# Second-layernorm transposes moved from the tensor engine to DMA transposes on the sync queue, with the residual load and spill order, the gate/up start and the down-projection start retimed

A Trainium2 kernel in raw Bass for eight cores, reviewed for correctness before it was run.

## The reference

~~~python
import numpy as np
import jax
import jax.numpy as jnp
def _softmax(x, axis=-1):
    return jax.nn.softmax(x, axis=axis)
def _gelu(x):
    return jax.nn.gelu(x, approximate=True)
def _silu(x):
    return jax.nn.silu(x)
def _sigmoid(x):
    return jax.nn.sigmoid(x)
def _layernorm(x, axis=-1, eps=1e-5):
    m = jnp.mean(x, axis=axis, keepdims=True)
    v = jnp.var(x, axis=axis, keepdims=True)
    return (x - m) / jnp.sqrt(v + eps)
def _scatter_add(tgt, idx, src, axis=0):
    return tgt.at[idx].add(src)
def _segment_sum(src, seg, n):
    return jax.ops.segment_sum(src, seg, n)
kernel_name = 'mk_seq_preln_d1_jaxref_2048_e87a02'
def setup_inputs(seed: int = 0):
    np.random.seed(seed)
    _w = jnp.asarray
    def _L0_attn_setup():
        import jax, jax.numpy as jnp
        import numpy as np
        H, DH, DR = (16, 128, 64)
        DN = DH - DR
        EPS = 1e-06
        def rmsnorm(x, w):
            return x * jax.lax.rsqrt(jnp.mean(x * x, axis=-1, keepdims=True) + EPS) * w
        def apply_rope(x, f):
            B, S, Hh, dr = x.shape
            xp = x.reshape(B, S, Hh, dr // 2, 2)
            x0, x1 = (xp[..., 0], xp[..., 1])
            cos, sin = (f[..., 0], f[..., 1])
            r0 = x0 * cos - x1 * sin
            r1 = x0 * sin + x1 * cos
            return jnp.stack([r0, r1], axis=-1).reshape(B, S, Hh, dr)
        key = jax.random.key(seed)
        ks = jax.random.split(key, 6)
        B, S, D, DL = (2, 2048, 2048, 512)
        x = jax.random.normal(ks[0], (B, S, D), jnp.float32)
        pos = jnp.arange(S, dtype=jnp.float32)[:, None]
        inv = 1.0 / 10000.0 ** (jnp.arange(0, DR, 2, dtype=jnp.float32) / DR)
        theta = pos * inv
        freqs = jnp.stack([jnp.cos(theta), jnp.sin(theta)], axis=-1)
        sc = lambda k, sh: jax.random.normal(k, sh, jnp.float32) * 0.02
        wq_w = sc(ks[1], (H * DH, D))
        wq_b = jnp.zeros((H * DH,), jnp.float32)
        wkv_a_w = sc(ks[2], (DL, D))
        wkv_b_w = sc(ks[3], (2 * H * DH, DL))
        norm_w = jnp.ones((DL,), jnp.float32)
        out_w = sc(ks[4], (D, H * DH))
        out_b = jnp.zeros((D,), jnp.float32)
        return dict(x=x, freqs=freqs, wq_w=wq_w, wq_b=wq_b, wkv_a_w=wkv_a_w, wkv_b_w=wkv_b_w, norm_w=norm_w, out_w=out_w, out_b=out_b)
    _L0_attn_in = _L0_attn_setup()
    def _L0_ffn_setup():
        import jax, jax.numpy as jnp
        import numpy as np
        B, S, H, I = (1, 64, 2048, 6144)
        def _quantized_matmul(x, w, scale):
            wq = w.astype(jnp.float8_e4m3fn).astype(x.dtype)
            y = jnp.einsum('bsi,io->bso', x, wq)
            return y * scale
        key = jax.random.key(seed)
        ks = jax.random.split(key, 7)
        return {'x': jax.random.normal(ks[0], (B, S, H), dtype=jnp.float32), 'gate_w': jax.random.normal(ks[1], (H, I), dtype=jnp.float32) * 0.02, 'up_w': jax.random.normal(ks[2], (H, I), dtype=jnp.float32) * 0.02, 'down_w': jax.random.normal(ks[3], (I, H), dtype=jnp.float32) * 0.02, 'gate_scale': jax.random.uniform(ks[4], (I,), dtype=jnp.float32, minval=0.5, maxval=1.5), 'up_scale': jax.random.uniform(ks[5], (I,), dtype=jnp.float32, minval=0.5, maxval=1.5), 'down_scale': jax.random.uniform(ks[6], (H,), dtype=jnp.float32, minval=0.5, maxval=1.5)}
    _L0_ffn_in = _L0_ffn_setup()
    _d = {
        "L0_attn_x": _L0_attn_in["x"],
        "L0_attn_freqs": _L0_attn_in["freqs"],
        "L0_attn_wq_w": _L0_attn_in["wq_w"],
        "L0_attn_wq_b": _L0_attn_in["wq_b"],
        "L0_attn_wkv_a_w": _L0_attn_in["wkv_a_w"],
        "L0_attn_wkv_b_w": _L0_attn_in["wkv_b_w"],
        "L0_attn_norm_w": _L0_attn_in["norm_w"],
        "L0_attn_out_w": _L0_attn_in["out_w"],
        "L0_attn_out_b": _L0_attn_in["out_b"],
        "L0_ffn_gate_w": _L0_ffn_in["gate_w"],
        "L0_ffn_up_w": _L0_ffn_in["up_w"],
        "L0_ffn_down_w": _L0_ffn_in["down_w"],
        "L0_ffn_gate_scale": _L0_ffn_in["gate_scale"],
        "L0_ffn_up_scale": _L0_ffn_in["up_scale"],
        "L0_ffn_down_scale": _L0_ffn_in["down_scale"],
    }
    _x0 = _d["L0_attn_x"]
    _d["L0_attn_x"] = jax.random.normal(jax.random.fold_in(jax.random.key(seed), 1), (4, 2048, 2048), dtype=_x0.dtype)
    del _x0
    return _d
def reference(L0_attn_x, L0_attn_freqs, L0_attn_wq_w, L0_attn_wq_b, L0_attn_wkv_a_w, L0_attn_wkv_b_w, L0_attn_norm_w, L0_attn_out_w, L0_attn_out_b, L0_ffn_gate_w, L0_ffn_up_w, L0_ffn_down_w, L0_ffn_gate_scale, L0_ffn_up_scale, L0_ffn_down_scale):
    def _L0_attn_ref(x, freqs, wq_w, wq_b, wkv_a_w, wkv_b_w, norm_w, out_w, out_b):
        import jax, jax.numpy as jnp
        import numpy as np
        H, DH, DR = (16, 128, 64)
        DN = DH - DR
        EPS = 1e-06
        def rmsnorm(x, w):
            return x * jax.lax.rsqrt(jnp.mean(x * x, axis=-1, keepdims=True) + EPS) * w
        def apply_rope(x, f):
            B, S, Hh, dr = x.shape
            xp = x.reshape(B, S, Hh, dr // 2, 2)
            x0, x1 = (xp[..., 0], xp[..., 1])
            cos, sin = (f[..., 0], f[..., 1])
            r0 = x0 * cos - x1 * sin
            r1 = x0 * sin + x1 * cos
            return jnp.stack([r0, r1], axis=-1).reshape(B, S, Hh, dr)
        B, S, D = x.shape
        lat = rmsnorm(x @ wkv_a_w.T, norm_w)
        kv = lat @ wkv_b_w.T
        q = (x @ wq_w.T + wq_b).reshape(B, S, H, DH)
        q = jnp.concatenate([q[..., :DN], apply_rope(q[..., DN:], freqs[:H])], axis=-1)
        k, v = jnp.split(kv, 2, axis=-1)
        k = k.reshape(B, S, H, DH)
        v = v.reshape(B, S, H, DH)
        k = jnp.concatenate([k[..., :DN], apply_rope(k[..., DN:], freqs[:H])], axis=-1)
        scale = 1.0 / jnp.sqrt(jnp.float32(DH))
        scores = jnp.einsum('bqhd,bkhd->bhqk', q, k) * scale
        mask = jnp.tril(jnp.ones((S, S), dtype=bool))
        scores = jnp.where(mask, scores, jnp.float32(-jnp.inf))
        attn = jax.nn.softmax(scores, axis=-1)
        o = jnp.einsum('bhqk,bkhd->bqhd', attn, v).reshape(B, S, H * DH)
        return o @ out_w.T + out_b
    def _L0_ffn_ref(x, gate_w, up_w, down_w, gate_scale, up_scale, down_scale):
        import jax, jax.numpy as jnp
        import numpy as np
        B, S, H, I = (1, 64, 2048, 6144)
        def _quantized_matmul(x, w, scale):
            wq = w.astype(jnp.float8_e4m3fn).astype(x.dtype)
            y = jnp.einsum('bsi,io->bso', x, wq)
            return y * scale
        gate = jax.nn.silu(_quantized_matmul(x, gate_w, gate_scale))
        up = _quantized_matmul(x, up_w, up_scale)
        fuse = gate * up
        return _quantized_matmul(fuse, down_w, down_scale)
    x = L0_attn_x
    x = x + _L0_attn_ref(_layernorm(x, axis=-1), L0_attn_freqs, L0_attn_wq_w, L0_attn_wq_b, L0_attn_wkv_a_w, L0_attn_wkv_b_w, L0_attn_norm_w, L0_attn_out_w, L0_attn_out_b)
    x = x + _L0_ffn_ref(_layernorm(x, axis=-1), L0_ffn_gate_w, L0_ffn_up_w, L0_ffn_down_w, L0_ffn_gate_scale, L0_ffn_up_scale, L0_ffn_down_scale)
    return x
~~~

## The kernel before

This version passed the check below.

Parts that the change does not touch are left out, as marked.

~~~python
import numpy as np
import ml_dtypes
import contextlib
import concourse.bass as bass
import concourse.mybir as mybir
from concourse.bass_utils import run_bass_kernel_spmd
from concourse.alu_op_type import AluOpType as Op
F32 = mybir.dt.float32
BF16 = mybir.dt.bfloat16
FP8 = mybir.dt.float8e4
I32 = mybir.dt.int32
AFT = mybir.ActivationFunctionType
AX = mybir.AxisListType
bfd = ml_dtypes.bfloat16
SS = 1.0 / float(np.sqrt(128.0))
SQRT_MAGIC = 0x1FBD1DF5
VW = 130
A_SPLIT = [5, 5, 6, 5, 5, 6]
def head_plan(h):
    steps = [[] for _ in range(12)]
    ends = [[] for _ in range(12)]
    def put(s, job, lo=0, n=None):
# ... lines 23 to 61 left out
UNITS = {"Q": 16, "K": 4, "V": 4, "N": 3, "X": 1, "Y": 1, "O": 4, "P": 16}
KIND_COUNT = {
# ... lines 64 to 72 left out
}
def count(job):
    return KIND_COUNT[job[0]](*job[1:])
def build_nc():
    nc = bass.Bass("TRN2", target_bir_lowering=False)
    def din(name, shape, dt=F32):
        return nc.dram_tensor(name, shape, dt, kind="ExternalInput")
# ... lines 80 to 94 left out
    out_d = nc.dram_tensor("out", [1024, 2048], F32, kind="ExternalOutput")
    res_d = nc.dram_tensor("res_scr", [1024, 2048], F32, kind="Internal")
    es = contextlib.ExitStack()
    sem = lambda n: es.enter_context(nc.semaphore(n))
    A = bass.AP
# ... lines 100 to 124 left out
    XQT = at("XQT", 16384, BF16, o_xqt)
    OT = at("OT", 16384, BF16, o_ot)
    LATT = at("LATT", 8192, BF16, o_latt)
    VB = [at("VBa", 8320, BF16, o_vb0), at("VBb", 8320, BF16, o_vb1)]
    KB = [at("KBa", 2048, BF16, o_kb), at("KBb", 2048, BF16, o_kb + 4096)]
    QB = [at("QBa", 1024, BF16, o_qb), at("QBb", 1024, BF16, o_qb + 2048)]
    WQ = [at(f"WQ{i}", 2048, BF16, o_wq + 4096 * i) for i in range(3)]
    WK = [at(f"WK{i}", 512, BF16, o_wk + 1024 * i) for i in range(2)]
    WV = [at(f"WV{i}", 2048, BF16, o_wv + 4096 * i) for i in range(2)]
    KSQ = at("KSQ", 2048, BF16, o_ksq)
    QSQ = at("QSQ", 1024, BF16, o_qsq)
    ON = [at("ONa", 512, BF16, o_on), at("ONb", 512, BF16, o_on + 1024)]
    P = [at(f"P{i}", 1024, BF16, o_p + 2048 * i) for i in range(4)]
    X = [at(f"X{i}", 2048, F32, o_ot + 8192 * i) for i in range(4)]
    XOT = [[at("XOTa", 4096, BF16, o_wq + 4096), at("XOTb", 4096, BF16, o_vb0 + 8320)],
           [at("XOTc", 4096, BF16, o_vb1), at("XOTd", 4096, BF16, o_vb1 + 8192)]]
    WKVA = [at(f"WKVA{i}", 2048, BF16, o_wolo + 4096 * i) for i in range(4)]
    WST = [at(f"WST{i}", 2048, F32, (o_vb0, o_vb1)[i // 2] + 8192 * (i % 2)) for i in range(4)]
    LATU = [at("LATUa", 2048, F32, o_wolo + 16384), at("LATUb", 2048, F32, o_bc)]
    LSQ = at("LSQ", 2048, BF16, o_wolo + 24576)
    DIAG = at("DIAG", 512, F32, o_wolo + 28672)
    XH = [at(f"XH{i}", 2048, BF16, o_ksq + 4096 * i) for i in range(4)]
    WO = ([at(f"WO{i}", 2048, BF16, o_wolo + 4096 * i) for i in range(8)]
          + [at(f"WO{8 + i}", 2048, BF16, o_vb0 + 4096 * i) for i in range(4)]
          + [at(f"WO{12 + i}", 2048, BF16, o_latt + 4096 * i) for i in range(4)])
    RES = [at("RES0", 2048, F32, o_wq), at("RES1", 2048, F32, o_wq + 8192), at("RES2", 2048, F32, o_kb),
           at("RES3", 2048, F32, o_ksq)]
    XH2 = [at("XHa", 2048, BF16, o_p), at("XHb", 2048, BF16, o_p + 4096)]
    X2T = at("X2T", 16384, BF16, o_xqt)
    W8 = [at(f"W8{i}", 4096, FP8, o_vb1 + 4096 * i) for i in range(4)]
    FUSE = at("FUSE", 49152, BF16, o_ot)
    SIL = [at(f"SIL{i}", 512, BF16, o_qb + 1024 * i) for i in range(3)]
    WD = [at("WDa", 24576, FP8, o_kb), at("WDb", 24576, FP8, o_xqt)]
    RB = [at(f"RB{i}", 512, F32, o_ksq + 2048 * i) for i in range(4)]
    OB = [at(f"OB{i}", 512, F32, o_ksq + 8192 + 2048 * i) for i in range(3)]
    OUTB = at("OUTB", 2048, F32, o_bc)
    DSC = at("DSC", 2048, F32, o_bc)
    CF = at("CF", 256, F32, o_cf)
    CB = at("CB", 512, BF16, o_cb)
    IDF, WQB, NORMW, GSC, USC = CF[:, 0:128], CF[:, 128:144], CF[:, 144:148], CF[:, 148:196], CF[:, 196:244]
    IDB, ONES, MASK = CB[:, 0:128], CB[:, 128:256], A(CB, 256, [[512, 128], [128, 2], [1, 128]])
# ... lines 166 to 172 left out
    WROPE = small("WROPE", 16)
    WQBG = small("WQBG", 16)
    EPSC = small("EPSC", 2)
    BNS = [small("BNSa", 24), small("BNSb", 24)]
    MV = [small(f"MV{i}", 2) for i in range(4)]
    SD = [small("SDa", 1), small("SDb", 1)]
    RSTD = small("RSTD", 8)
    NM = small("NM", 2)
    M2 = small("M2", 1)
    DG = small("DG", 2)
    ONEF = small("ONEF", 128)
    SDL = small("SDL", 16)
    RSL = small("RSL", 16)
    NBS = small("NBS", 2)
    XX = small("XX", 1)
    Y0 = small("Y0", 1)
    YR = small("YR", 1)
    YT = small("YT", 1)
    NEGB = small("NEGB", 2)
    RL = small("RL", 4)
    PS = es.enter_context(nc.psum_tensor("PS", [128, 4096], F32))
    def bank(i, lo=0, hi=512):
        return PS[:, i * 512 + lo:i * 512 + hi]
    def bankb(i):
        return PS[:, i * 512:(i + 1) * 512].bitcast(BF16)
    d_x = [sem(f"d_x{i}") for i in range(4)]
    d_const = sem("d_const")
    d_idb = sem("d_idb")
    d_outb = sem("d_outb")
    d_dsc = sem("d_dsc")
    d_wkva = [sem(f"d_wkva{i}") for i in range(4)]
    d_wq = [sem(f"d_wq{i}") for i in range(3)]
    d_wk = [sem(f"d_wk{i}") for i in range(2)]
    d_wv = [sem(f"d_wv{i}") for i in range(2)]
    d_wo = [sem(f"d_wo{i}") for i in range(4)]
    d_r = [sem(f"d_r{i}") for i in range(4)]
    d_spill = [sem(f"d_spill{i}") for i in range(4)]
    d_gu = [sem(f"d_gu{i}") for i in range(4)]
    d_dn = [sem(f"d_dn{i}") for i in range(2)]
    d_rb = [sem(f"d_rb{i}") for i in range(4)]
    d_ob = [sem(f"d_ob{i}") for i in range(3)]
    v_chain = sem("v_chain")
    v_c2 = sem("v_c2")
    v_var = sem("v_var")
    v_xh = sem("v_xh")
    v_diag = sem("v_diag")
    v_latt = sem("v_latt")
# ... lines 220 to 228 left out
    v_ones = sem("v_ones")
    v_add = sem("v_add")
    v_fuse = sem("v_fuse")
    v_out = sem("v_out")
    s_sd = sem("s_sd")
    s_t = sem("s_t")
    s_lsq = sem("s_lsq")
    s_lat = sem("s_lat")
# ... lines 237 to 244 left out
    t_rope = sem("t_rope")
    t_t = sem("t_t")
    t_lat = sem("t_lat")
    t_ss = sem("t_ss")
    t_bc = sem("t_bc")
    t_q = sem("t_q")
    t_k = sem("t_k")
    t_n = sem("t_n")
    t_x = sem("t_x")
# ... lines 254 to 257 left out
    t_av = sem("t_av")
    t_p = sem("t_p")
    t_g = sem("t_g")
    t_u = sem("t_u")
    t_d = sem("t_d")
    ENDED = {"T": t_t, "Q": t_q, "K": t_k, "N": t_n, "X": t_x, "Y": t_y, "V": t_v, "O": t_o, "P": t_p}
    EVICTED = {"T": s_t, "Q": v_q, "K": s_k, "N": v_n, "X": v_x, "Y": v_y, "V": v_v, "O": s_o, "P": v_add}
    PLAN = [head_plan(h) for h in range(16)]
    order = [(("T", n, half), 6 + half) for n in range(16) for half in range(2)]
    order += first_plan()
    for h in range(16):
        for st in PLAN[h][0]:
            order += [(job, 6 + job[2] % 2 if job[0] == "P" else 6 if job[0] in "QNXY" else 7)
                      for job, lo, _ in st if lo == 0]
    order += [(("P", 0, 2), 6), (("P", 0, 3), 7), (("O", 15, 1), 6)]
    order += [(("T", 16 + t, half), 6 + half) for t in range(8) for half in range(2)]
    BANK = dict(order)
    assert len(BANK) == len(order)
    BEFORE = {}
    latest = {}
    for job, b in order:
        BEFORE[job] = latest.get(b)
        latest[b] = job
    def evicted(job):
        if job[0] == "V":
            return (s_v, job[2] + 1) if job[1] == 0 and job[2] < 8 else (v_v, count(job) - 8)
        return EVICTED[job[0]], count(job)
    def ring(job):
        return BANK[job]
    def ring_prev(job):
        return BEFORE[job]
    PLANNED = [job for job, _ in first_plan()]
    SIDE = {(tb, dl): [] for tb in range(1, 4) for dl in range(4)}
# ... lines 291 to 297 left out
    def lat_bank(tb, dl):
        return dl if tb == 0 else dl % 2
    def step(gs):
        h, s = divmod(gs, 12)
        qb, j = (0, s) if s < 4 else (1, s - 4)
        off = max(0, j - 4 * qb) * 128
        return h, s, qb, j, off
    def masked(s):
        return s < 4 or s >= 8
    def mask_count(gs):
        h, s = divmod(gs, 12)
        return 8 * h + (s + 1 if s < 4 else s - 3)
    def p_ap(gs, lo, n):
        return A(P[gs % 4], lo, [[1024, 128], [512, 2], [1, n]])
    def out_bank(t, d):
        return 6 + d % 2 if t == 0 else d
    def ffn_order():
        return [(2 * g + k, qb) for g in range(24) for qb in range(2) for k in range(2)]
    FFN = ffn_order()
    FIDX = {x: i for i, x in enumerate(FFN)}
    def sync_prog(e):
        def load_x(n):
            if n >= 4:
                e.wait_ge(v_xh, n - 3)
            src = xq_d if n < 8 else xo_d
            e.dma_start(out=X[n % 4][:, :], in_=src.ap()[(n % 8) * 128:(n % 8 + 1) * 128, :]).then_inc(d_x[n % 4], 16)
        def load_wkva(dl):
            e.dma_start(out=WST[dl][:, :], in_=wkva_d.ap()[dl, :, :]).then_inc(d_wkva[dl], 16)
        load_x(0)
        e.dma_start(out=CB[:, :], in_=cb_d.ap()[:, :]).then_inc(d_idb, 16)
        e.dma_start(out=CF[:, :], in_=cf_d.ap()[:, :]).then_inc(d_const, 16)
        e.dma_start(out=C2s[0:64, :], in_=c2_d.ap()[:, :]).then_inc(d_const, 16)
        e.dma_start(out=M2s[0:64, :], in_=m2_d.ap()[:, :]).then_inc(d_const, 16)
        load_x(1)
        load_wkva(0)
        load_x(2)
        load_wkva(1)
        load_x(3)
        load_x(4)
        load_wkva(2)
        load_x(5)
        load_wkva(3)
        for n in range(6, 16):
            load_x(n)
        e.wait_ge(v_latt, 16)
        e.dma_start(out=OUTB[:, :], in_=A(outb_d, 0, [[0, 128], [1, 2048]])).then_inc(d_outb, 16)
        for t in range(8):
            if t < 2:
                e.wait_ge(t_q, count(("Q", 15, 1)))
                e.wait_ge(t_k, count(("K", 15, 3)))
            elif t < 4:
                e.wait_ge(t_av, 192)
                e.wait_ge(t_o, 32)
            else:
                e.wait_ge(d_spill[t % 4], 16 * (t // 4))
                e.wait_ge(v_xh, 16 + t - 3)
            e.dma_start(out=RES[t % 4][:, :], in_=xq_d.ap()[t * 128:(t + 1) * 128, :]).then_inc(d_r[t % 4], 16)
            if t >= 2:
                e.wait_ge(v_add, 4 * (t - 1))
                e.dma_start(out=res_d.ap()[(t - 2) * 128:(t - 1) * 128, :],
                            in_=RES[(t - 2) % 4][:, :]).then_inc(d_spill[(t - 2) % 4], 16)
        for t in range(6, 8):
            e.wait_ge(v_add, 4 * (t + 1))
            e.dma_start(out=res_d.ap()[t * 128:(t + 1) * 128, :],
                        in_=RES[t % 4][:, :]).then_inc(d_spill[t % 4], 16)
        for i in range(4):
            e.wait_ge(d_spill[i], 32)
        e.wait_ge(v_xh, 24)
        e.dma_start(out=DSC[:, :], in_=A(dsc_d, 0, [[0, 128], [1, 2048]])).then_inc(d_dsc, 16)
        for m in range(32):
            db, t = divmod(m, 8)
            if m >= 4:
                e.wait_ge(v_out, m - 3)
            else:
                e.wait_ge(t_t, 48)
            e.dma_start(out=RB[m % 4][:, :],
                        in_=res_d.ap()[t * 128:(t + 1) * 128, db * 512:(db + 1) * 512]).then_inc(d_rb[m % 4], 16)
            if m >= 3:
                q = m - 3
                e.wait_ge(v_out, q + 1)
                e.dma_start(out=out_d.ap()[(q % 8) * 128:(q % 8 + 1) * 128, (q // 8) * 512:(q // 8 + 1) * 512],
                            in_=OB[q % 3][:, :]).then_inc(d_ob[q % 3], 16)
        for q in range(29, 32):
            e.wait_ge(v_out, q + 1)
            e.dma_start(out=out_d.ap()[(q % 8) * 128:(q % 8 + 1) * 128, (q // 8) * 512:(q // 8 + 1) * 512],
                        in_=OB[q % 3][:, :]).then_inc(d_ob[q % 3], 16)
        for i in range(3):
            e.wait_ge(d_ob[i], 16 * len(range(i, 32, 3)))
    def gpsimd_prog(e):
        def load_wo(c0, c1):
            for c in range(c0, c1):
                e.dma_start(out=WO[c][:, :], in_=wo_d.ap()[c * 128:(c + 1) * 128, :]).then_inc(d_wo[c // 4], 16)
        def load_wd(db, k):
            e.dma_start(out=WD[db % 2][:, k * 4096:(k + 1) * 4096],
                        in_=dn_d.ap()[db, :, k * 4096:(k + 1) * 4096]).then_inc(d_dn[db % 2], 16)
        for h in range(16):
            if h == 0:
                e.wait_ge(v_xh, 5)
            elif h == 1:
                e.wait_ge(t_lat, 12)
            elif h >= 3:
                e.wait_ge(t_q, count(("Q", h - 3, 1)))
            e.dma_start(out=WQ[h % 3][:, :], in_=wq_d.ap()[h, :, :]).then_inc(d_wq[h % 3], 16)
            if h >= 2:
                e.wait_ge(t_k, count(("K", h - 2, 3)))
            e.dma_start(out=WK[h % 2][:, :], in_=wk_d.ap()[h, :, :]).then_inc(d_wk[h % 2], 16)
            if h in (0, 1, 3, 7):
                g = (0, 1, 3, 7).index(h)
                if g >= 2:
                    e.wait_ge(t_v, count(("V", g - 2, 15)))
                e.dma_start(out=WV[g % 2][:, :], in_=wv_d.ap()[g, :, :]).then_inc(d_wv[g % 2], 16)
            if 4 <= h < 8:
                load_wo(2 * (h - 4), 2 * (h - 4) + 2)
        e.wait_ge(t_av, 144)
        load_wo(8, 12)
        e.wait_ge(t_k, count(("K", 15, 3)))
        load_wo(12, 16)
        e.wait_ge(t_av, 192)
        for i in range(4):
            e.dma_start(out=W8[i][:, :], in_=gu_d.ap()[i, :, :]).then_inc(d_gu[i], 16)
        for io in range(4, 48):
            last = FIDX[(io - 4, 1)]
            e.wait_ge(t_u, last + 1)
            e.dma_start(out=W8[io % 4][:, :], in_=gu_d.ap()[io, :, :]).then_inc(d_gu[io % 4], 16)
            if io == 14:
                for i in range(4):
                    e.wait_ge(d_spill[i], 32)
                e.wait_ge(v_xh, 24)
            if io in range(14, 38, 4):
                load_wd(0, (io - 14) // 4)
# ... lines 428 to 436 left out
    def vector_prog(e):
# ... lines 438 to 448 left out
        def normalise(n):
# ... lines 450 to 452 left out
            if n >= 4:
                e.wait_ge(t_t, count(("T", n - 4, 1)))
            e.tensor_scalar(XH[n % 4][:, :], X[n % 4][:, :], MV[n % 4][:, 0:1], RSTD[:, n % 8:n % 8 + 1],
                            Op.subtract, Op.mult).then_inc(v_xh, 1)
        def diagonal(tb):
            r = RSL[:, 4 * tb:4 * tb + 4]
# ... lines 459 to 472 left out
        def evict(job):
            kind = job[0]
            b = ring(job)
            if kind == "Q":
                _, h, qb = job
                e.wait_ge(t_q, count(job))
                e.tensor_scalar(QB[h % 2][:, qb * 512:(qb + 1) * 512], bank(b), WROPE[:, h:h + 1],
                                WQBG[:, h:h + 1], Op.mult, Op.add).then_inc(v_q, 1)
                if qb == 1:
                    e.wait_ge(v_q, count(job))
                    e.tensor_mul(QSQ[:, :], QB[h % 2][:, :], QB[h % 2][:, :]).then_inc(v_qsq, 1)
            elif kind == "K":
                _, h, tb = job
                if tb == 3:
                    e.wait_ge(s_k, count(job))
                    e.tensor_mul(KSQ[:, :], KB[h % 2][:, :], KB[h % 2][:, :]).then_inc(v_ksq, 1)
            elif kind == "V":
                _, g, tt = job
                if g == 0 and tt < 8:
                    return
                e.wait_ge(t_v, count(job))
                e.tensor_copy(A(VB[g % 2], tt * 4 * VW, [[8320, 128], [VW, 4], [1, 128]]),
                              bank(b)).then_inc(v_v, 1)
            elif kind == "N":
                e.wait_ge(t_n, count(job))
                e.tensor_reduce(NM[:, 0:1], bank(b, 0, 16), AX.X, Op.max)
                e.tensor_reduce(NM[:, 1:2], bank(b, 16, 24), AX.X, Op.max).then_inc(v_n, 1)
            elif kind == "X":
                e.wait_ge(t_x, count(job))
                chain(e.tensor_reduce(M2[0:2, 0:1], PS[0:2, b * 512:b * 512 + 128], AX.X, Op.max))
                e.tensor_scalar(DG[0:2, 0:2], IDF[0:2, 0:2], M2[0:2, 0:1], None, Op.mult).then_inc(v_x, 1)
            elif kind == "Y":
                h = job[1]
                e.wait_ge(t_y, count(job))
                chain(e.tensor_copy(NBS[:, 0:2], bank(b, 0, 2)))
                chain(e.tensor_scalar(XX[:, 0:1], NBS[:, 0:1], NBS[:, 1:2], None, Op.mult))
# ... lines 509 to 522 left out
        def heads_out(gs):
# ... lines 524 to 529 left out
            chain(e.reciprocal(RL[:, 2 * bk:2 * bk + 2], A(PS, b * 512 + 128, [[4096, 128], [256, 2]])))
            if bk == 0 and h > 0:
                e.wait_ge(t_o, count(("O", h - 1, qb)))
            for k in range(2):
                ins = e.tensor_scalar(ON[qb][:, (2 * bk + k) * 128:(2 * bk + k + 1) * 128],
# ... lines 535 to 570 left out
        def add(t, d):
            r = RES[t % 4]
            if d == 0:
                e.wait_ge(v_res, t + 1)
            e.wait_ge(t_p, 4 * t + d + 1)
            e.tensor_add(r[:, d * 512:(d + 1) * 512], bank(out_bank(t, d)), r[:, d * 512:(d + 1) * 512]).then_inc(v_add, 1)
            e.wait_ge(v_add, 4 * t + d + 1)
            ins = e.bn_stats(BNS[t % 2][:, 6 * d:6 * d + 6], r[:, d * 512:(d + 1) * 512])
            if d == 3:
                chain(ins)
                e.bn_aggr(MV[t % 4][:, 0:2], BNS[t % 2][:, 0:24]).then_inc(v_var, 1)
        def residual(t, q):
            if q == 0:
                e.wait_ge(d_outb, 16)
                e.wait_ge(d_r[t % 4], 16 * (t // 4 + 1))
            r = RES[t % 4][:, q * 512:(q + 1) * 512]
            ins = e.tensor_add(r, r, OUTB[:, q * 512:(q + 1) * 512])
            if q == 3:
                ins.then_inc(v_res, 1)
        mask(0)
        for h in range(16):
            for s in range(12):
                gs = h * 12 + s
                for job in PLAN[h][1][s]:
                    if job[0] == "P":
                        add(job[1], job[2])
                    elif job[0] != "O":
                        evict(job)
                if gs + 1 < 192:
                    mask(gs + 1)
                if gs > 0:
                    heads_out(gs - 1)
                if h == 15 and 2 <= s < 6:
                    residual(0, s - 2)
        heads_out(191)
        for t in range(8):
            r = RES[t % 4]
            for d in range(4):
                if t > 0 or d > 1:
                    add(t, d)
            e.wait_ge(v_var, 16 + t + 1)
            e.wait_ge(s_sd, 16 + t + 1)
            chain(e.reciprocal(RSTD[:, t % 8:t % 8 + 1], SD[t % 2][:, 0:1]))
            if t >= 2:
                e.wait_ge(t_t, count(("T", 16 + t - 2, 1)))
            e.tensor_scalar(XH2[t % 2][:, :], r[:, :], MV[t % 4][:, 0:1], RSTD[:, t % 8:t % 8 + 1],
                            Op.subtract, Op.mult).then_inc(v_xh, 1)
            if t < 7:
                for q in range(4):
                    residual(t + 1, q)
        for f, (io, qb) in enumerate(FFN):
            e.wait_ge(t_u, f + 1)
            e.wait_ge(s_silu, f + 1)
            e.scalar_tensor_tensor(FUSE[:, io * 1024 + qb * 512:io * 1024 + qb * 512 + 512], bank(2 * (f % 3) + 1),
                                   USC[:, io:io + 1], SIL[f % 3][:, :], Op.mult, Op.mult).then_inc(v_fuse, 1)
        e.wait_ge(d_dsc, 16)
        for m in range(32):
            db, t = divmod(m, 8)
            e.wait_ge(t_d, m + 1)
            if m >= 3:
                e.wait_ge(d_ob[m % 3], 16 * (m // 3))
            chain(e.tensor_mul(OB[m % 3][:, :], bank(6 + m % 2), DSC[:, db * 512:(db + 1) * 512]))
            e.wait_ge(d_rb[m % 4], 16 * (m // 4 + 1))
            e.tensor_add(OB[m % 3][:, :], OB[m % 3][:, :], RB[m % 4][:, :]).then_inc(v_out, 1)
    def scalar_prog(e):
        def sqrt_var(n):
            e.wait_ge(v_var, n + 1)
            if n >= 2:
                e.wait_ge(v_xh, n - 1)
            e.activation(SD[n % 2][:, 0:1], MV[n % 4][:, 1:2], AFT.Sqrt, bias=EPSC[:, 0:1], scale=1.0).then_inc(s_sd, 1)
        def transposed(n):
            for half in range(2):
                job = ("T", n, half)
                e.wait_ge(t_t, count(job))
                if n < 8:
                    out = A(XQT, half * 8 * 1024 + n * 128, [[16384, 128], [1024, 8], [1, 128]])
                elif n < 16:
                    out = A(XOT[n // 4 - 2][half], (n % 4) * 128, [[4096, 128], [512, 8], [1, 128]])
                else:
                    out = A(X2T, half * 8 * 1024 + (n - 16) * 128, [[16384, 128], [1024, 8], [1, 128]])
                e.activation(out, bankb(ring(job)), AFT.Identity).then_inc(s_t, 1)
        def lat_out(tb, dl):
            e.wait_ge(t_lat, 4 * tb + dl + 1)
            if tb > 0:
                e.wait_ge(t_ss, tb)
            e.activation(LSQ[:, dl * 512:(dl + 1) * 512], bank(lat_bank(tb, dl)), AFT.Square).then_inc(s_lsq, 1)
            if tb > 1:
                e.wait_ge(v_latt, 4 * (tb - 1))
            e.activation(LATU[tb % 2][:, dl * 512:(dl + 1) * 512], bank(lat_bank(tb, dl)), AFT.Identity,
                         scale=NORMW[:, dl:dl + 1]).then_inc(s_lat, 1)
        def cast(dl):
            e.wait_ge(d_wkva[dl], 16)
            e.activation(WKVA[dl][:, :], WST[dl][:, :], AFT.Identity).then_inc(s_cast, 1)
        def rms(tb):
            e.wait_ge(t_ss, tb + 1)
            e.activation(SDL[:, 4 * tb:4 * tb + 4], bank(4, 0, 4), AFT.Sqrt, bias=EPSC[:, 1:2],
                         scale=1.0 / 512).then_inc(s_rs, 1)
        def evict(job):
            if job[0] == "K":
                _, h, tb = job
                e.wait_ge(t_k, count(job))
                e.activation(KB[h % 2][:, tb * 512:(tb + 1) * 512], bank(ring(job)), AFT.Identity).then_inc(s_k, 1)
            elif job[0] == "V" and job[1] == 0 and job[2] < 8:
                _, g, tt = job
                e.wait_ge(t_v, count(job))
                e.activation(A(VB[0], tt * 4 * VW, [[8320, 128], [VW, 4], [1, 128]]), bank(ring(job)),
                             AFT.Identity).then_inc(s_v, 1)
            elif job[0] == "O":
                _, h, qb = job
                e.wait_ge(t_o, count(job))
                e.activation(OT[:, h * 1024 + qb * 512:h * 1024 + qb * 512 + 512], bankb(ring(job))[:, 0:512],
                             AFT.Identity).then_inc(s_o, 1)
# ... lines 683 to 717 left out
                    evict(job)
        rms(3)
        for job, _ in first_plan()[12:]:
            evict(job)
        exps(0)
        for h in range(16):
            for s in range(12):
                gs = h * 12 + s
                if gs + 1 < 192:
                    exps(gs + 1)
                for job in PLAN[h][1][s]:
                    evict(job)
        evict(("O", 15, 1))
        for t in range(8):
            sqrt_var(16 + t)
            transposed(16 + t)
        for f, (io, qb) in enumerate(FFN):
            e.wait_ge(t_g, f + 1)
            if f >= 3:
                e.wait_ge(v_fuse, f - 2)
            e.activation(SIL[f % 3][:, :], bank(2 * (f % 3)), AFT.Silu, scale=GSC[:, io:io + 1]).then_inc(s_silu, 1)
    def tensor_prog(e):
        def ring_free(job):
            before = ring_prev(job)
            if before is not None:
                e.wait_ge(*evicted(before))
        def transposes(n, xh):
            e.wait_ge(v_xh, n + 1)
            for half in range(2):
                job = ("T", n, half)
                ring_free(job)
                for k in range(8):
                    c = half * 8 + k
                    mm = e.matmul(bankb(ring(job))[:, k * 128:(k + 1) * 128], xh[:, c * 128:(c + 1) * 128], IDB,
                                  is_transpose=True, start=(k == 0), stop=(k == 7))
                mm.then_inc(t_t, 1)
        def xh_block(c, tb):
            if tb < 2:
                return XQT[:, c * 1024 + tb * 512:c * 1024 + tb * 512 + 512]
            return XOT[tb - 2][c // 8][:, (c % 8) * 512:(c % 8 + 1) * 512]
        def lat(tb, dl, lo=0, hi=512):
            if lo == 0:
                if tb == 0:
                    e.wait_ge(s_cast, dl + 1)
                else:
                    e.wait_ge(s_lat, 4 * tb + dl - 1)
            if dl == 0:
                e.wait_ge(s_t, 8 * tb + hi // 64)
            for c in range(16):
                x = XQT[:, c * 1024 + tb * 512 + lo:c * 1024 + tb * 512 + hi] if tb < 2 else xh_block(c, tb)
                mm = e.matmul(bank(lat_bank(tb, dl), lo, hi), WKVA[dl][:, c * 128:(c + 1) * 128], x,
                              start=(c == 0), stop=(c == 15))
            if hi == 512:
                mm.then_inc(t_lat, 1)
        def sumsq(tb):
# ... lines 773 to 775 left out
            for i in range(4):
                for dl in range(4):
                    mm = e.matmul(bank(4, i, i + 1), LSQ[:, dl * 512 + i * 128:dl * 512 + (i + 1) * 128], ONES[:, 0:1],
                                  start=(i == 0 and dl == 0), stop=(dl == 3), skip_group_check=True)
            mm.then_inc(t_ss, 1)
        def broadcast(tb):
# ... lines 782 to 785 left out
        def work(job, lo, n):
# ... lines 787 to 795 left out
            if kind == "Q":
                _, h, qb = job
                if lo == 0 and qb == 0:
                    e.wait_ge(d_wq[h % 3], 16 * (h // 3 + 1))
                for c in range(lo, lo + n):
                    mm = e.matmul(bank(b), WQ[h % 3][:, c * 128:(c + 1) * 128], xh_block(c, qb),
                                  start=(c == 0), stop=(c == 15))
            elif kind == "K":
                _, h, tb = job
                if lo == 0 and tb == 0:
                    e.wait_ge(d_wk[h % 2], 16 * (h // 2 + 1))
                if lo == 0 and h == 0:
                    e.wait_ge(v_latt, 4 * (tb + 1))
                for dl in range(lo, lo + n):
                    mm = e.matmul(bank(b), WK[h % 2][:, dl * 128:(dl + 1) * 128],
                                  LATT[:, dl * 2048 + tb * 512:dl * 2048 + tb * 512 + 512],
                                  start=(dl == 0), stop=(dl == 3))
            elif kind == "V":
                _, g, tt = job
                if lo == 0 and tt == 0:
                    e.wait_ge(d_wv[g % 2], 16 * (g // 2 + 1))
                if lo == 0 and g == 0:
                    e.wait_ge(v_latt, 4 * (tt // 4 + 1))
                for dl in range(lo, lo + n):
                    mm = e.matmul(bank(b), LATT[:, dl * 2048 + tt * 128:dl * 2048 + (tt + 1) * 128],
                                  WV[g % 2][:, dl * 512:(dl + 1) * 512], start=(dl == 0), stop=(dl == 3))
            elif kind == "N":
                h = job[1]
                if lo == 0:
                    e.wait_ge(v_ksq, h + 1)
                    e.wait_ge(v_qsq, h + 1)
                for k in range(8 * lo, 8 * (lo + n)):
                    sq = KSQ[:, k * 128:(k + 1) * 128] if k < 16 else QSQ[:, (k - 16) * 128:(k - 15) * 128]
                    mm = e.matmul(bank(b, k, k + 1), sq, ONES[:, 0:1], start=(k == 0), stop=(k == 23))
            elif kind == "X":
                e.wait_ge(v_n, job[1] + 1)
                mm = e.matmul(PS[0:2, b * 512:b * 512 + 128], NM[:, 0:2], IDF, start=True, stop=True)
            elif kind == "Y":
                e.wait_ge(v_x, job[1] + 1)
                mm = e.matmul(bank(b, 0, 2), ONEF[0:2, 0:128], DG[0:2, 0:2], start=True, stop=True)
            elif kind == "P":
                _, t, d = job
                if lo == 0 and d == 0:
                    e.wait_ge(s_o, 29)
                for c in range(lo, lo + n):
# ... lines 841 to 844 left out
                    mm = e.matmul(bank(b), OT[:, c * 1024 + t * 128:c * 1024 + (t + 1) * 128],
                                  WO[c][:, d * 512:(d + 1) * 512], start=(c == 0), stop=(c == 15))
            else:
                _, h, qb = job
                e.wait_ge(v_on, 4 * h + 2 * qb + 2)
# ... lines 850 to 854 left out
        def scores(gs):
            h, s, qb, j, off = step(gs)
            if s == 0:
                e.wait_ge(s_k, count(("K", h, 3)))
                e.wait_ge(v_q, count(("Q", h, 1)))
            if gs >= 2:
                e.wait_ge(s_exp, gs - 1)
# ... lines 862 to 866 left out
        def values(gs):
            h, s, qb, j, off = step(gs)
            g = h // 4
            if s == 0 and h % 4 == 0:
                e.wait_ge(*evicted(("V", g, 15)))
                e.wait_ge(s_v, 8)
                e.wait_ge(v_ones, 2)
            if masked(s):
                e.wait_ge(v_mask, mask_count(gs))
            else:
                e.wait_ge(s_exp, gs + 1)
            i0 = max(0, j - 4 * qb)
            for i in range(i0, 4):
                bk = i // 2
                if j == 0 and i % 2 == 0 and h * 2 + qb > 0:
                    e.wait_ge(v_on, 4 * h + 2 * qb + bk - 1)
                for o in range(2):
                    mm = e.matmul(bank(4 + bk, 256 * (i % 2), 256 * (i % 2) + 129),
                                  P[gs % 4][:, o * 512 + i * 128:o * 512 + (i + 1) * 128],
                                  A(VB[g % 2], ((o * 8 + j) * 4 + h % 4) * VW, [[8320, 128], [1, 129]]),
                                  start=(j == 0 and o == 0 and i % 2 == 0),
                                  stop=(j == 4 * qb + i and o == 1), skip_group_check=True)
            mm.then_inc(t_av, 1)
        e.wait_ge(d_idb, 16)
# ... lines 891 to 938 left out
        work(("P", 0, 2), 0, 16)
        work(("P", 0, 3), 0, 16)
        work(("O", 15, 1), 0, 4)
        for t in range(1, 8):
            for d in range(4):
                if t == 1:
                    e.wait_ge(s_exp, 192)
                else:
                    e.wait_ge(v_add, 4 * (t - 1) + d + 1)
                if t == 4 and d == 0:
                    e.wait_ge(s_o, 32)
                for c in range(16):
                    mm = e.matmul(bank(d), OT[:, c * 1024 + t * 128:c * 1024 + (t + 1) * 128],
                                  WO[c][:, d * 512:(d + 1) * 512], start=(c == 0), stop=(c == 15))
                mm.then_inc(t_p, 1)
                if d == 1:
                    transposes(16 + t - 1, XH2[(t - 1) % 2])
        for f, (io, qb) in enumerate(FFN):
            if qb == 0:
                e.wait_ge(d_gu[io % 4], 16 * (io // 4 + 1))
            if f == 0:
                e.wait_ge(v_add, 32)
            if f == 2:
                e.wait_ge(s_t, 48)
            if f < 2:
                e.wait_ge(s_t, 40)
            if f >= 3:
                e.wait_ge(s_silu, f - 2)
            for c in range(16):
                mm = e.matmul(bank(2 * (f % 3)), W8[io % 4][:, c * 128:(c + 1) * 128],
                              X2T[:, c * 1024 + qb * 512:c * 1024 + qb * 512 + 512], start=(c == 0), stop=(c == 15))
            mm.then_inc(t_g, 1)
            if f >= 3:
                e.wait_ge(v_fuse, f - 2)
            for c in range(16):
                mm = e.matmul(bank(2 * (f % 3) + 1), W8[io % 4][:, 2048 + c * 128:2048 + (c + 1) * 128],
                              X2T[:, c * 1024 + qb * 512:c * 1024 + qb * 512 + 512], start=(c == 0), stop=(c == 15))
            mm.then_inc(t_u, 1)
            if f == 0:
                transposes(23, XH2[1])
        e.wait_ge(v_fuse, 96)
        for m in range(32):
            db, t = divmod(m, 8)
            if t == 0:
                e.wait_ge(d_dn[db % 2], 96 * (db // 2 + 1))
            if m >= 2:
                e.wait_ge(v_out, m - 1)
            for c in range(48):
                mm = e.matmul(bank(6 + m % 2), FUSE[:, c * 1024 + t * 128:c * 1024 + (t + 1) * 128],
                              WD[db % 2][:, c * 512:(c + 1) * 512], start=(c == 0), stop=(c == 47))
            mm.then_inc(t_d, 1)
    with nc.Block() as blk:
        blk.sync(sync_prog)
        blk.gpsimd(gpsimd_prog)
        blk.vector(vector_prog)
        blk.scalar(scalar_prog)
        blk.tensor(tensor_prog)
    es.close()
    return nc
_NC = [None]
def kernel(L0_attn_x, L0_attn_freqs, L0_attn_wq_w, L0_attn_wq_b, L0_attn_wkv_a_w,
           L0_attn_wkv_b_w, L0_attn_norm_w, L0_attn_out_w, L0_attn_out_b,
           L0_ffn_gate_w, L0_ffn_up_w, L0_ffn_down_w, L0_ffn_gate_scale,
           L0_ffn_up_scale, L0_ffn_down_scale):
# ... lines 1003 to 1059 left out
~~~

## The change

The second layernorm's output used to be transposed on TensorE through banks 6 and 7 and copied to `X2T` by ScalarE. This version has the sync queue issue one DMA transpose per 128-row tile from `XH2` straight into `X2T`, counted on a new semaphore `d_turn`, which frees both engines. The sync program is reordered into load, spill, transpose and reload. The gate/up matmuls wait only for the banks and the half of `X2T` they use, and the down projection starts before the last four fused blocks exist.

~~~diff
--- before.py
+++ after.py
@@ -199,8 +199,9 @@
     d_const = sem("d_const")
     d_idb = sem("d_idb")
     d_outb = sem("d_outb")
     d_dsc = sem("d_dsc")
+    d_turn = sem("d_turn")
     d_wkva = [sem(f"d_wkva{i}") for i in range(4)]
     d_wq = [sem(f"d_wq{i}") for i in range(3)]
     d_wk = [sem(f"d_wk{i}") for i in range(2)]
     d_wv = [sem(f"d_wv{i}") for i in range(2)]
@@ -269,9 +270,8 @@
         for st in PLAN[h][0]:
             order += [(job, 6 + job[2] % 2 if job[0] == "P" else 6 if job[0] in "QNXY" else 7)
                       for job, lo, _ in st if lo == 0]
     order += [(("P", 0, 2), 6), (("P", 0, 3), 7), (("O", 15, 1), 6)]
-    order += [(("T", 16 + t, half), 6 + half) for t in range(8) for half in range(2)]
     BANK = dict(order)
     assert len(BANK) == len(order)
     BEFORE = {}
     latest = {}
@@ -340,27 +340,26 @@
         for n in range(6, 16):
             load_x(n)
         e.wait_ge(v_latt, 16)
         e.dma_start(out=OUTB[:, :], in_=A(outb_d, 0, [[0, 128], [1, 2048]])).then_inc(d_outb, 16)
-        for t in range(8):
-            if t < 2:
-                e.wait_ge(t_q, count(("Q", 15, 1)))
-                e.wait_ge(t_k, count(("K", 15, 3)))
-            elif t < 4:
+        def load_res(t):
+            e.dma_start(out=RES[t % 4][:, :], in_=xq_d.ap()[t * 128:(t + 1) * 128, :]).then_inc(d_r[t % 4], 16)
+        e.wait_ge(t_q, count(("Q", 15, 1)))
+        e.wait_ge(t_k, count(("K", 15, 3)))
+        for t in range(4):
+            if t == 2:
                 e.wait_ge(t_av, 192)
                 e.wait_ge(t_o, 32)
-            else:
-                e.wait_ge(d_spill[t % 4], 16 * (t // 4))
-                e.wait_ge(v_xh, 16 + t - 3)
-            e.dma_start(out=RES[t % 4][:, :], in_=xq_d.ap()[t * 128:(t + 1) * 128, :]).then_inc(d_r[t % 4], 16)
-            if t >= 2:
-                e.wait_ge(v_add, 4 * (t - 1))
-                e.dma_start(out=res_d.ap()[(t - 2) * 128:(t - 1) * 128, :],
-                            in_=RES[(t - 2) % 4][:, :]).then_inc(d_spill[(t - 2) % 4], 16)
-        for t in range(6, 8):
+            load_res(t)
+        for t in range(8):
             e.wait_ge(v_add, 4 * (t + 1))
-            e.dma_start(out=res_d.ap()[t * 128:(t + 1) * 128, :],
-                        in_=RES[t % 4][:, :]).then_inc(d_spill[t % 4], 16)
+            e.dma_start(out=res_d.ap()[t * 128:(t + 1) * 128, :], in_=RES[t % 4][:, :]).then_inc(d_spill[t % 4], 16)
+            e.wait_ge(v_xh, 16 + t + 1)
+            e.dma_start_transpose(out=A(X2T, t * 128, [[16384, 128], [1024, 16], [1, 128]]),
+                                  in_=XH2[t % 2][:, :]).then_inc(d_turn, 16)
+            if t < 4:
+                e.wait_ge(d_spill[t % 4], 16)
+                load_res(t + 4)
         for i in range(4):
             e.wait_ge(d_spill[i], 32)
         e.wait_ge(v_xh, 24)
         e.dma_start(out=DSC[:, :], in_=A(dsc_d, 0, [[0, 128], [1, 2048]])).then_inc(d_dsc, 16)
@@ -368,9 +367,9 @@
             db, t = divmod(m, 8)
             if m >= 4:
                 e.wait_ge(v_out, m - 3)
             else:
-                e.wait_ge(t_t, 48)
+                e.wait_ge(d_turn, 128)
             e.dma_start(out=RB[m % 4][:, :],
                         in_=res_d.ap()[t * 128:(t + 1) * 128, db * 512:(db + 1) * 512]).then_inc(d_rb[m % 4], 16)
             if m >= 3:
                 q = m - 3
@@ -611,9 +610,9 @@
             e.wait_ge(v_var, 16 + t + 1)
             e.wait_ge(s_sd, 16 + t + 1)
             chain(e.reciprocal(RSTD[:, t % 8:t % 8 + 1], SD[t % 2][:, 0:1]))
             if t >= 2:
-                e.wait_ge(t_t, count(("T", 16 + t - 2, 1)))
+                e.wait_ge(d_turn, 16 * (t - 1))
             e.tensor_scalar(XH2[t % 2][:, :], r[:, :], MV[t % 4][:, 0:1], RSTD[:, t % 8:t % 8 + 1],
                             Op.subtract, Op.mult).then_inc(v_xh, 1)
             if t < 7:
                 for q in range(4):
@@ -643,12 +642,10 @@
                 job = ("T", n, half)
                 e.wait_ge(t_t, count(job))
                 if n < 8:
                     out = A(XQT, half * 8 * 1024 + n * 128, [[16384, 128], [1024, 8], [1, 128]])
-                elif n < 16:
+                else:
                     out = A(XOT[n // 4 - 2][half], (n % 4) * 128, [[4096, 128], [512, 8], [1, 128]])
-                else:
-                    out = A(X2T, half * 8 * 1024 + (n - 16) * 128, [[16384, 128], [1024, 8], [1, 128]])
                 e.activation(out, bankb(ring(job)), AFT.Identity).then_inc(s_t, 1)
         def lat_out(tb, dl):
             e.wait_ge(t_lat, 4 * tb + dl + 1)
             if tb > 0:
@@ -729,9 +726,8 @@
                     evict(job)
         evict(("O", 15, 1))
         for t in range(8):
             sqrt_var(16 + t)
-            transposed(16 + t)
         for f, (io, qb) in enumerate(FFN):
             e.wait_ge(t_g, f + 1)
             if f >= 3:
                 e.wait_ge(v_fuse, f - 2)
@@ -950,19 +946,18 @@
                 for c in range(16):
                     mm = e.matmul(bank(d), OT[:, c * 1024 + t * 128:c * 1024 + (t + 1) * 128],
                                   WO[c][:, d * 512:(d + 1) * 512], start=(c == 0), stop=(c == 15))
                 mm.then_inc(t_p, 1)
-                if d == 1:
-                    transposes(16 + t - 1, XH2[(t - 1) % 2])
         for f, (io, qb) in enumerate(FFN):
             if qb == 0:
                 e.wait_ge(d_gu[io % 4], 16 * (io // 4 + 1))
             if f == 0:
+                e.wait_ge(v_add, 30)
+                e.wait_ge(d_turn, 64)
+            if f == 1:
                 e.wait_ge(v_add, 32)
             if f == 2:
-                e.wait_ge(s_t, 48)
-            if f < 2:
-                e.wait_ge(s_t, 40)
+                e.wait_ge(d_turn, 128)
             if f >= 3:
                 e.wait_ge(s_silu, f - 2)
             for c in range(16):
                 mm = e.matmul(bank(2 * (f % 3)), W8[io % 4][:, c * 128:(c + 1) * 128],
@@ -973,18 +968,20 @@
             for c in range(16):
                 mm = e.matmul(bank(2 * (f % 3) + 1), W8[io % 4][:, 2048 + c * 128:2048 + (c + 1) * 128],
                               X2T[:, c * 1024 + qb * 512:c * 1024 + qb * 512 + 512], start=(c == 0), stop=(c == 15))
             mm.then_inc(t_u, 1)
-            if f == 0:
-                transposes(23, XH2[1])
-        e.wait_ge(v_fuse, 96)
+        e.wait_ge(v_fuse, 92)
         for m in range(32):
             db, t = divmod(m, 8)
+            if m == 4:
+                e.wait_ge(v_fuse, 96)
             if t == 0:
                 e.wait_ge(d_dn[db % 2], 96 * (db // 2 + 1))
             if m >= 2:
                 e.wait_ge(v_out, m - 1)
             for c in range(48):
+                if m == 0 and c == 46:
+                    e.wait_ge(v_fuse, 94)
                 mm = e.matmul(bank(6 + m % 2), FUSE[:, c * 1024 + t * 128:c * 1024 + (t + 1) * 128],
                               WD[db % 2][:, c * 512:(c + 1) * 512], start=(c == 0), stop=(c == 47))
             mm.then_inc(t_d, 1)
     with nc.Block() as blk:
~~~

## The check

The check is the build for the chip, then a run in the instruction-level simulator with its race detector on. The run must end, and the outputs must be finite and agree with the reference within bounds. The ways it can end:

A. it passes
B. a data race: two accesses to the same memory (SBUF, PSUM or DRAM) that nothing orders, a PSUM bank conflict among them
C. a semaphore race: a wait that different increments can meet, or an increment or clear that is not ordered with a wait and can change what the wait sees
D. deadlock or hang: instructions wait on each other for ever, whether the build finds the cycle, the simulator stops, or the run times out
E. NaN or inf turns up in an output or on the way
F. wrong values: finite, but they differ from the reference by more than the check allows
G. a read of memory that was never written or still holds another tile's data, or an access out of bounds
H. the build refuses the kernel: no space, an operand or instruction that the hardware rules do not allow, or a check of the builder such as low-precision accumulation
I. the chip stops the program with an error

## The review, before the run

**`d_turn`, the place of least trust.** Eight transposes each do `.then_inc(d_turn, 16)`. The waits are `16 * (t - 1)` on VectorE, 64 and 128 on TensorE, and 128 on sync. The final 128 is the sum of all increments and is unambiguous. The intermediate values are doubtful.

Sync issues transpose t after `e.wait_ge(v_xh, 16 + t + 1)`, and never waits for transpose t-1 to land. VectorE at trip t waits only for `16 * (t - 1)` before writing `XH2[t % 2]`. Transposes t-1 and t may therefore be in flight together.

- At t=2 VectorE waits for 16 before overwriting `XH2[0]`, the source of transpose 0. Transpose 1 needs only `v_xh` 18, which VectorE signals before this wait. Its +16 is unordered with the wait, and shares of both transposes can add up to 16 while transpose 0 still reads `XH2[0]`.
- For f=0 TensorE waits for 64, meaning tiles 0 to 3. Transpose 4 needs VectorE's wait for 48 and `v_xh` 21, not transpose 3's completion. The sum 64 alone does not tell {0,1,2,3} from {0,1,2,4}, but TensorE waits for `v_add` 30 first, which VectorE posts after its own `d_turn` wait for 80.

The Trainium skill's DMA page says that one queue does not give completion order and that two in-flight DMAs sharing a semaphore can fill each other's count. Elsewhere the kernel keeps one semaphore per slot for its rotated buffers (`d_x`, `d_r`, `d_spill`, `d_rb`, `d_ob`). Here `d_turn` would need two semaphores by t%2, or a wait on the previous transpose before the next is issued. Simulated timing would probably finish each transpose well before the next, but a detector that looks at ordering should object.

**The transpose operand.** The source is bf16 [128, 2048] and the destination `[[16384,128],[1024,16],[1,128]]`. It has a 2-byte dtype, 128 partitions, a 256-byte offset step and SBUF as target, and is issued from SP. The block layout matches what the matmuls read at `c * 1024 + qb * 512`. Whether the builder takes this 3-D output is not visible. All transposes use one stream, so cross-stream corruption does not arise.

**`RES`.** `load_res(t + 4)` follows `v_xh` 17+t (VectorE has finished reading) and `d_spill[t % 4]` 16 (the spill has landed). Each `d_spill` reaches 32. Safe.

**Deadlock.** Residual t+1 needs a load that sync issued at trip t-3 or earlier. VectorE's `d_turn` wait needs transpose t-2, whose `v_xh` is already posted. No cycle.

**PSUM.** f=0 uses banks 0 and 1, freed by adds 29 and 30 (`v_add` 30). f=1 uses banks 2 and 3 (`v_add` 32). Banks 4 and 5 follow `heads_out(191)` in VectorE order. Down uses banks 6 and 7: O(15,1) is covered by `s_o` 32 at t=4, and P(0,3) by `v_add`. Safe.

**Down start.** f=92 to 95 are (46,0), (47,0), (46,1), (47,1). `v_fuse` 92 covers c up to 45, 94 at c=46 covers t<4, and 96 at m=4 covers the rest. Safe.

**Reused memory.** `X2T` covers `XQT`, whose last readers precede sync's wait on the final `t_q`. `OB` overlays `XH2`, but VectorE writes it after `t_d`, behind TensorE's wait for 128. `RB` loads wait for 128, `d_spill` 32 and `v_xh` 24. Safe.

**Removed T jobs.** `t_t` stops at 32 and `s_t` loses its last 16. Every visible wait on the old totals is replaced.

**Numerics.** The transpose moves bf16 without change, so values match the earlier version if ordering holds.

Chances: A 18%, B 7%, C 53%, D 2%, E 1%, F 4%, G 2%, H 12%, I 1%.

Forecast: C.

## The result

The version failed with a semaphore race.

~~~text
SemaphoreRace: DVE (I-2178) waits for semaphore $108 d_turn >= 16, which can be met by SP (I-215) (incremented it to 16) and also by SP (I-221) (incremented it to 32): on hardware the wait may pass after either.
~~~

## The repair

A later version passed the same check. Against the failing version:

~~~diff
--- before.py
+++ after.py
@@ -194,19 +194,19 @@
     def bank(i, lo=0, hi=512):
         return PS[:, i * 512 + lo:i * 512 + hi]
     def bankb(i):
         return PS[:, i * 512:(i + 1) * 512].bitcast(BF16)
     d_x = [sem(f"d_x{i}") for i in range(4)]
     d_const = sem("d_const")
     d_idb = sem("d_idb")
     d_outb = sem("d_outb")
     d_dsc = sem("d_dsc")
-    d_turn = sem("d_turn")
+    d_turn = [sem("d_turn0"), sem("d_turn1")]
     d_wkva = [sem(f"d_wkva{i}") for i in range(4)]
     d_wq = [sem(f"d_wq{i}") for i in range(3)]
     d_wk = [sem(f"d_wk{i}") for i in range(2)]
     d_wv = [sem(f"d_wv{i}") for i in range(2)]
     d_wo = [sem(f"d_wo{i}") for i in range(4)]
     d_r = [sem(f"d_r{i}") for i in range(4)]
     d_spill = [sem(f"d_spill{i}") for i in range(4)]
     d_gu = [sem(f"d_gu{i}") for i in range(4)]
     d_dn = [sem(f"d_dn{i}") for i in range(2)]
@@ -349,32 +349,33 @@
             if t == 2:
                 e.wait_ge(t_av, 192)
                 e.wait_ge(t_o, 32)
             load_res(t)
         for t in range(8):
             e.wait_ge(v_add, 4 * (t + 1))
             e.dma_start(out=res_d.ap()[t * 128:(t + 1) * 128, :], in_=RES[t % 4][:, :]).then_inc(d_spill[t % 4], 16)
             e.wait_ge(v_xh, 16 + t + 1)
             e.dma_start_transpose(out=A(X2T, t * 128, [[16384, 128], [1024, 16], [1, 128]]),
-                                  in_=XH2[t % 2][:, :]).then_inc(d_turn, 16)
+                                  in_=XH2[t % 2][:, :]).then_inc(d_turn[t % 2], 16)
             if t < 4:
                 e.wait_ge(d_spill[t % 4], 16)
                 load_res(t + 4)
         for i in range(4):
             e.wait_ge(d_spill[i], 32)
         e.wait_ge(v_xh, 24)
         e.dma_start(out=DSC[:, :], in_=A(dsc_d, 0, [[0, 128], [1, 2048]])).then_inc(d_dsc, 16)
         for m in range(32):
             db, t = divmod(m, 8)
             if m >= 4:
                 e.wait_ge(v_out, m - 3)
             else:
-                e.wait_ge(d_turn, 128)
+                for i in range(2):
+                    e.wait_ge(d_turn[i], 64)
             e.dma_start(out=RB[m % 4][:, :],
                         in_=res_d.ap()[t * 128:(t + 1) * 128, db * 512:(db + 1) * 512]).then_inc(d_rb[m % 4], 16)
             if m >= 3:
                 q = m - 3
                 e.wait_ge(v_out, q + 1)
                 e.dma_start(out=out_d.ap()[(q % 8) * 128:(q % 8 + 1) * 128, (q // 8) * 512:(q // 8 + 1) * 512],
                             in_=OB[q % 3][:, :]).then_inc(d_ob[q % 3], 16)
         for q in range(29, 32):
             e.wait_ge(v_out, q + 1)
@@ -605,19 +606,19 @@
         for t in range(8):
             r = RES[t % 4]
             for d in range(4):
                 if t > 0 or d > 1:
                     add(t, d)
             e.wait_ge(v_var, 16 + t + 1)
             e.wait_ge(s_sd, 16 + t + 1)
             chain(e.reciprocal(RSTD[:, t % 8:t % 8 + 1], SD[t % 2][:, 0:1]))
             if t >= 2:
-                e.wait_ge(d_turn, 16 * (t - 1))
+                e.wait_ge(d_turn[t % 2], 16 * (t // 2))
             e.tensor_scalar(XH2[t % 2][:, :], r[:, :], MV[t % 4][:, 0:1], RSTD[:, t % 8:t % 8 + 1],
                             Op.subtract, Op.mult).then_inc(v_xh, 1)
             if t < 7:
                 for q in range(4):
                     residual(t + 1, q)
         for f, (io, qb) in enumerate(FFN):
             e.wait_ge(t_u, f + 1)
             e.wait_ge(s_silu, f + 1)
             e.scalar_tensor_tensor(FUSE[:, io * 1024 + qb * 512:io * 1024 + qb * 512 + 512], bank(2 * (f % 3) + 1),
@@ -946,23 +947,25 @@
                 for c in range(16):
                     mm = e.matmul(bank(d), OT[:, c * 1024 + t * 128:c * 1024 + (t + 1) * 128],
                                   WO[c][:, d * 512:(d + 1) * 512], start=(c == 0), stop=(c == 15))
                 mm.then_inc(t_p, 1)
         for f, (io, qb) in enumerate(FFN):
             if qb == 0:
                 e.wait_ge(d_gu[io % 4], 16 * (io // 4 + 1))
             if f == 0:
                 e.wait_ge(v_add, 30)
-                e.wait_ge(d_turn, 64)
+                for i in range(2):
+                    e.wait_ge(d_turn[i], 32)
             if f == 1:
                 e.wait_ge(v_add, 32)
             if f == 2:
-                e.wait_ge(d_turn, 128)
+                for i in range(2):
+                    e.wait_ge(d_turn[i], 64)
             if f >= 3:
                 e.wait_ge(s_silu, f - 2)
             for c in range(16):
                 mm = e.matmul(bank(2 * (f % 3)), W8[io % 4][:, c * 128:(c + 1) * 128],
                               X2T[:, c * 1024 + qb * 512:c * 1024 + qb * 512 + 512], start=(c == 0), stop=(c == 15))
             mm.then_inc(t_g, 1)
             if f >= 3:
                 e.wait_ge(v_fuse, f - 2)
             for c in range(16):
~~~

## Why

The fault is one semaphore that counts DMAs which can be in flight together, waited on at intermediate totals. The increment is `in_=XH2[t % 2][:, :]).then_inc(d_turn, 16)` in the sync loop. The first wait to suffer is VectorE's `e.wait_ge(d_turn, 16 * (t - 1))`.

That wait asks for 16 in one trip only, t=2. There it protects `XH2[0]`, the source of transpose 0, which VectorE is about to overwrite.

The order of events, counted out:

- Sync issues transpose 0 once `v_xh` has reached 17. It then waits for `d_spill[0]` and loads tile 4, but does not wait on `d_turn` before the next transpose.
- Sync then waits for `v_add` 8, spills tile 1 and waits for `v_xh` 18. VectorE posts that in its trip t=1.
- Transpose 1 may now start. VectorE's t=2 wait lies after the posting of `v_xh` 18 and does not hold transpose 1 back.

So nothing orders transpose 1's +16 after the wait for 16, or after the completion of transpose 0. From the first transpose to the second, the sync program has a wait, a load, a wait, a spill, a wait and the transpose. That is six instructions, which matches I-215 and I-221. The message says just this: the wait can be met by the increment to 16 and also by the one to 32.

The same arithmetic applies to the later VectorE waits, 32 to 96: transpose t-1 is always free to run before trip t waits. The tool reported only the first, so these rest on the code. Both waits for 128 need all eight increments and were sound.

The repair splits the counter: `d_turn = [sem("d_turn0"), sem("d_turn1")]` with `.then_inc(d_turn[t % 2], 16)`. VectorE now runs `e.wait_ge(d_turn[t % 2], 16 * (t // 2))`.

On that semaphore the earlier increments are transposes t-2, t-4 and so on, `t // 2` in all. The next one is transpose t, which needs `v_xh` 16+t+1, and VectorE posts that only after this wait. Each semaphore therefore never has two unfinished increments at once, and each value has one meaning.

TensorE's two waits for 32 at f=0 now name transposes 0 and 2 on one semaphore and 1 and 3 on the other. Transpose 4 cannot touch the first before 32, because VectorE's trip t=4 waits for 32 first. Transpose 5 and the second semaphore are alike.

This is a cure, since the wait now proves that the wanted transpose has landed. Two transposes may still overlap, but they count apart. The paired waits for 64 in the sync loop and at f=2 only carry the split over; the old 128 was not at fault.

The transpose operand, the `RES` order, the `v_add` 30 and 32 waits and the staged `v_fuse` waits are the same in the version that passed. They had no part in the failure.

The evidence does not settle whether the simulated transposes ever overlapped in time, or whether any output of the failing version would have been wrong.

## On a chip

It could do harm: the Trainium skill's DMA page says that up to 16 engines post a DMA's increments separately, and reports stale data when two DMAs in flight shared a semaphore. Here VectorE could overwrite `XH2[0]` while transpose 0 still reads it (the code). How often the two transposes would overlap is not shown.

## The review in hindsight

The review was right, and named the very wait that the tool reported. The deciding step was to ask, at t=2, which increments were already allowed: "Transpose 1 needs only `v_xh` 18, which VectorE signals before this wait." From there it followed that the +16 of transpose 1 has no order against the wait for 16.

It also separated the sound total of 128 from the intermediate values, and proposed two semaphores by t%2, which is the repair that passed. Its remaining doubt, whether the builder takes the 3-D transpose output, is closed by the repaired version, which keeps that operand unchanged and passes. Its arguments on banks, `RES` and the staged down start also stand, as those lines passed unchanged.

## What to carry to other kernels

When DMAs share a semaphore, check each wait below the final total: list every increment that can be issued before the waiter gets past, and if there are more than the wait counts, and the extra ones are not held until the earlier ones have landed, the value is ambiguous. Issuing from one queue in program order does not give completion order. For a buffer used in rotation, keep one semaphore per slot, and check that the next DMA on that semaphore cannot be issued until the earlier one has been waited for, unless the wait takes their total. Take this check again when work moves from a compute engine to DMA, because here each tile's signal became a DMA completion on one shared counter.
